# A change to a kernel

A Trainium2 kernel in raw Bass. Each change is traced through the code before it is run; then its result is given, and at the end why.

## The inputs

From the reference program:

~~~python
kernel_name = 'mk_macaron_d2_jaxref_r8_e40b61'
~~~

The reference program's inputs, by name, type and shape:

~~~text
L0_attn_x: float32 [4, 1024, 128]
L0_attn_wq: float32 [128, 16, 64]
L0_attn_bq: float32 [16, 64]
L0_attn_wk: float32 [128, 16, 64]
L0_attn_bk: float32 [16, 64]
L0_attn_wv: float32 [128, 16, 64]
L0_attn_bv: float32 [16, 64]
L0_attn_wo: float32 [16, 64, 128]
L0_attn_bo: float32 [128]
L0_ffn_Wq: float32 [128, 128]
L0_ffn_Wk_c: float32 [128, 32]
L0_ffn_Wv_c: float32 [128, 32]
L0_ffn_Wk: float32 [32, 128]
L0_ffn_Wv: float32 [32, 128]
L0_ffn_Wo: float32 [128, 128]
L0_ffn_W_shared_in: float32 [128, 512]
L0_ffn_W_shared_out: float32 [256, 128]
L0_ffn_W1_shared: float32 [128, 512]
L0_ffn_W2_experts: float32 [8, 256, 128]
L0_ffn_Wg_gate: float32 [128, 2]
L0_ffn_We_gate: float32 [128, 8]
L0_ffn_group_bias: float32 [2]
L0_ffn_expert_bias: float32 [8]
L0_ffn_norm1_w: float32 [128]
L0_ffn_norm2_w: float32 [128]
L1_attn_W_qkv: float32 [128, 3072]
L1_attn_b_qkv: float32 [3072]
L1_attn_W_out: float32 [1024, 128]
L1_attn_b_out: float32 [128]
L1_ffn_gate_w: float32 [14, 128]
L1_ffn_w1: float32 [14, 128, 256]
L1_ffn_b1: float32 [14, 256]
L1_ffn_w2: float32 [14, 256, 128]
L1_ffn_b2: float32 [14, 128]
~~~

## The kernel

This version passes the check below. Parts that the changes do not touch are left out, as marked.

~~~python
from contextlib import ExitStack
from itertools import count
import numpy as np
import concourse.bass as bass
from concourse import mybir
F32 = mybir.dt.float32
BF16 = mybir.dt.bfloat16
ALU = mybir.AluOpType
ACT = mybir.ActivationFunctionType
AX = mybir.AxisListType
P = 128
BATCH, SEQ, D = 4, 1024, 128
TOKENS = BATCH * SEQ
BT = 512
# ... lines 15 to 17 left out
HALVES = SEQ // BT
H0, DH = 16, 8
GH = 4
NG = H0 // GH
PARTS = 3
# ... lines 23 to 25 left out
VW = 32
KT = SEQ // P
# ... lines 28 to 32 left out
MAXT = 30
assert MAXT >= (2 * SEQ + E1 * (P - 1)) // P
LN_EPS, RMS_EPS, LIN_EPS = 1e-5, 1e-6, 1e-6
LOWEST = -3e38
class Chain:
    def __init__(self, engine, sem, start=0):
        self.engine, self.sem, self.start, self.n = engine, sem, start, 0
# ... lines 40 to 44 left out
    def link(self, ins):
        self.tick(ins)
        self.wait()
def bc(ap, dims):
    return bass.AP(ap.tensor, ap.offset, [list(ap.ap[0])] + [list(d) for d in dims])
def build(nc, a, out):
    SEMS.clear()
    FRONT.clear()
    with ExitStack() as ctx:
        X = ctx.enter_context(nc.sbuf_tensor("X", [P, NT + TPB, D], F32))
        XN = ctx.enter_context(nc.sbuf_tensor("XN", [P, NT, D], F32))
        XNT = ctx.enter_context(nc.sbuf_tensor("XNT", [P, TOKENS], F32))
        IDN = ctx.enter_context(nc.sbuf_tensor("IDN", [P, P], F32))
        PS = ctx.enter_context(nc.psum_tensor("PS", [P, 8, BT], F32))
        PW = ctx.enter_context(nc.sbuf_tensor("PW", [P, TPB], F32))
        scratch = dict(
            QQ=nc.dram_tensor("q_parts", [BATCH * H0, PARTS, DH, SEQ], BF16, kind="Internal").ap(),
            KK=nc.dram_tensor("k_parts", [BATCH * H0, DH, PARTS, SEQ], BF16, kind="Internal").ap(),
            V=nc.dram_tensor("v_heads", [BATCH * NG, SEQ, GH * DH], F32, kind="Internal").ap(),
# ... lines 64 to 66 left out
            O=nc.dram_tensor("o_heads", [BATCH * NG + 1, P, SEQ], F32, kind="Internal").ap(),
# ... lines 68 to 89 left out
STAGES = count()
SEMS, FRONT = [], []
def stage(nc, ctx, sems=SEMS):
    number = next(STAGES)
    def sb(name, shape, dt=F32):
        return ctx.enter_context(nc.sbuf_tensor(f"{name}_{number}", shape, dt))
    def sem(name):
        sems.append(nc.alloc_semaphore(f"{name}_{number}"))
        return sems[-1]
    return sb, sem
def clear_semaphores(nc, sems=SEMS):
    nc.clear_and_free_semaphores(list(sems))
    nc.all_engine_barrier()
    sems.clear()
def start(nc, a, g):
    X, IDN, PW = g["X"], g["IDN"], g["PW"]
    with ExitStack() as ctx:
        _, sem = stage(nc, ctx)
        loaded = sem("loaded")
        with nc.Block() as block:
            @block.sync
            def _(sp):
# ... lines 112 to 115 left out
            def _(pool):
                pool.memset(X[:, NT:NT + TPB, :], 0.0)
                pool.memset(PW[:, :], -0.5)
class LayerNorm:
    COPIES = NBLK
    def __init__(self, g, sb, sem, normalised=0, turned=0):
        self.done, self.done_turned = normalised, turned
        self.X, self.XN, self.XNT, self.IDN, self.PS, self.PW = (g[k] for k in ("X", "XN", "XNT", "IDN", "PS", "PW"))
# ... lines 124 to 141 left out
    def normalise(self, dve, n):
        u = n % 2
        dve.wait_ge(self.rstd_done, n + 1)
        for j in range(TPB):
            dve.tensor_scalar(self.XN[:, TPB * n + j, :], self.X[:, TPB * n + j, :], self.mv[:, u, j, 0:1],
                              self.rs[:, u, j:j + 1], ALU.subtract, ALU.mult).then_inc(self.normed, 1)
# ... lines 148 to 158 left out
    def turn(self, pe, n, bank):
# ... lines 160 to 163 left out
    def copy(self, act, n, bank):
        act.wait_ge(self.turned, n + 1)
        act.activation(self.XNT[:, BT * n:BT * (n + 1)], self.PS[:, bank, :], ACT.Copy).then_inc(self.copied, 1)
# ... lines 167 to 179 left out
    def tensor(self, pe, between=None):
        for n in range(NBLK):
            if n >= self.done_turned:
                if n >= 2:
                    pe.wait_ge(self.copied, n - 1)
                self.turn(pe, n, n % 2)
# ... lines 186 to 223 left out
def rope(nc, a, g, output, ln):
    with ExitStack() as ctx:
        sb, sem = stage(nc, ctx)
        buffers = dict(
            Q=sb("ra_q", [P, 2, GH, SEQ], BF16),
            K=sb("ra_k", [P, 2, GH, SEQ], BF16),
            QO=sb("ra_qo", [P, 2, GH // 2, SEQ], BF16),
            KO=sb("ra_ko", [P, 2, GH // 2, SEQ], BF16),
            VA=sb("ra_va", [P, 2, KT, GH, VW]),
            PR=sb("ra_p", [P, 2, GH, BT]),
        )
        project = Projection(a, g, sb, sem, buffers, output.ot, ln)
        rope_attention(nc, g, buffers, sb, sem, project, output)
class Projection:
    HELD = 4
    def __init__(self, a, g, sb, sem, buffers, room, ln):
# ... lines 240 to 248 left out
        self.ROT = sb("rp_rot", [P, 2, SEQ])
# ... lines 250 to 252 left out
        self.parts = sb("rp_parts", [P, self.HELD, PARTS, 2, BT], BF16)
        self.vs = sb("rp_vs", [P, self.HELD, TPB, D])
        self.ones = sb("rp_ones", [PARTS, SEQ], BF16)
        (self.s_ld, self.s_w, self.s_wt, self.s_pj, self.s_rd, self.s_pv, self.s_v, self.s_qk, self.s_high, self.s_res,
         self.s_mid, self.s_low, self.s_set, self.s_one) = (sem("rp_" + n) for n in (
# ... lines 258 to 261 left out
    SETS = 3
    def sync(self, sp, first):
# ... lines 264 to 269 left out
        sp.dma_start(self.ROT[:, :, :], a["c_rope"].rearrange("t p s -> p t s")).then_inc(self.s_ld, 16)
        for m in range(NBLK):
            b, u = divmod(m, 2)
            sp.wait_ge(self.s_v, m + 1)
            for gi in range(NG):
                sp.dma_start(g["V"][NG * b + gi, u * BT:(u + 1) * BT, :].rearrange("(j p) c -> p j c", p=P),
                             self.vs[:, m % self.HELD, :, gi * GH * DH:(gi + 1) * GH * DH]
                             ).then_inc(self.s_vst[m % self.HELD], 16)
            sp.wait_ge(self.s_low, m + 1)
            h, cols, heads = m % self.HELD, slice(u * BT, (u + 1) * BT), slice(H0 * b, H0 * (b + 1))
            for w in range(PARTS):
                sp.dma_start(g["QQ"][heads, w, :, cols], self.parts[:, h, w, 0, :]).then_inc(self.s_st[h], 16)
            sp.dma_start(g["KK"][heads, :, :, cols].rearrange("h d w s -> (h d) w s"),
                         self.parts[:, h, :, 1, :]).then_inc(self.s_st[h], 16)
            if m == 3:
                self.stored(sp, 2)
                first()
        sp.wait_ge(self.s_set, 1)
        K = self.buffers["K"]
        sp.dma_start(K[KMAX:KROWS, :, :, :].rearrange("w u j s -> w (u j) s"),
                     bc(self.ones[:, :], [[0, 2 * GH], [1, SEQ]])).then_inc(self.s_one, 16)
        sp.wait_ge(self.s_set, self.SETS)
        self.stored(sp, NBLK)
    def stored(self, sp, blocks):
        for m in range(max(0, blocks - self.HELD), blocks):
            sp.wait_ge(self.s_vst[m % self.HELD], 16 * NG * (m // self.HELD + 1))
            sp.wait_ge(self.s_st[m % self.HELD], 16 * (PARTS + 1) * (m // self.HELD + 1))
    def tensor(self, pe):
        IDN, PS, XNT = self.g["IDN"], self.g["PS"], self.g["XNT"]
        def project(m):
# ... lines 300 to 310 left out
            mm.then_inc(self.s_pv, 1)
        def between(n):
# ... lines 313 to 322 left out
            elif n >= 3:
                if n == 3:
                    pe.wait_ge(self.s_w, 6)
                project(n - 3)
        self.ln.tensor(pe, between)
        for m in range(NBLK - 3, NBLK):
            project(m)
        pe.wait_ge(self.s_rd, 2 * NBLK)
        pe.wait_ge(self.s_v, NBLK)
    def gpsimd(self, pool):
        pool.memset(self.ones[:, :], 1.0).then_inc(self.s_set, 1)
        self.ln.gpsimd(pool)
        pool.wait_ge(self.ln.normed, TPB * NBLK)
        VA = self.buffers["VA"]
        pool.memset(VA[:, :, :, :, :], 0.0).then_inc(self.s_set, 1)
        pool.wait_ge(self.s_set, 2)
        pool.memset(VA[:, :, :, :, DH:DH + 1], 1.0).then_inc(self.s_set, 1)
    def vector(self, dve, maxima):
        PS, W = self.g["PS"], self.W
        def rotate(m):
            u, cols = m % 2, slice(m % 2 * BT, (m % 2 + 1) * BT)
            if m >= 2:
                dve.wait_ge(self.s_qk, m - 1)
            for half in range(2):
                dve.wait_ge(self.s_pj, 2 * m + 1 + half)
                dve.tensor_tensor(self.t[:, u, half, :, :], PS[:, 2 + 2 * half:4 + 2 * half, :],
                                  bc(self.ROT[:, half, cols], [[0, 2], [1, BT]]), ALU.mult).then_inc(self.s_rd, 1)
        def add(m):
# ... lines 351 to 355 left out
            dve.tensor_tensor(self.qk[:, u, :, :], self.t[:, u, 0, :, :], self.t[:, u, 1, :, :], ALU.add).then_inc(self.s_qk, 1)
        def low(m):
            u, h = m % 2, m % self.HELD
            dve.wait_ge(self.s_mid, m + 1)
            dve.tensor_tensor(self.parts[:, h, 2, :, :], self.res[:, u, :, :], self.parts[:, h, 1, :, :],
                               ALU.subtract).then_inc(self.s_low, 1)
        def rest(m):
            u = m % 2
            dve.wait_ge(self.s_high, m + 1)
            if m >= 2:
                dve.wait_ge(self.s_mid, m - 1)
                dve.wait_ge(self.s_low, m - 1)
            dve.tensor_tensor(self.res[:, u, :, :], self.qk[:, u, :, :], self.parts[:, m % self.HELD, 0, :, :],
                              ALU.subtract).then_inc(self.s_res, 1)
        def between(n):
# ... lines 371 to 374 left out
            elif n == 2:
# ... lines 376 to 381 left out
                dve.tensor_scalar(wv[:, 2:4, :, 0], wv[:, 0:2, :, 1], -1.0, None, ALU.mult).then_inc(self.s_w, 1)
# ... lines 383 to 401 left out
    def scalar(self, act):
        PS, h = self.g["PS"], self.HELD
        def values(m):
            act.wait_ge(self.s_pv, m + 1)
            if m >= h:
                act.wait_ge(self.s_vst[m % h], 16 * NG * (m // h))
            act.activation(self.vs[:, m % h, :, :], PS[:, 6, :].rearrange("p (j c) -> p j c", j=TPB), ACT.Copy).then_inc(self.s_v, 1)
        def high(m):
            act.wait_ge(self.s_qk, m + 1)
            if m >= h:
                act.wait_ge(self.s_st[m % h], 16 * (PARTS + 1) * (m // h))
            act.activation(self.parts[:, m % h, 0, :, :], self.qk[:, m % 2, :, :], ACT.Copy).then_inc(self.s_high, 1)
        def mid(m):
            act.wait_ge(self.s_res, m + 1)
            act.activation(self.parts[:, m % h, 1, :, :], self.res[:, m % 2, :, :], ACT.Copy).then_inc(self.s_mid, 1)
        def between(n):
            if n >= 4:
                values(n - 4)
                high(n - 4)
            if n >= 5:
                mid(n - 5)
        self.ln.scalar(act, between)
        for m in range(NBLK - 4, NBLK):
            values(m)
            high(m)
            mid(m - 1)
        mid(NBLK - 1)
def rope_attention(nc, g, buffers, sb, sem, project, output_rows):
    IDN, PS, QQ, KK, V, O = (g[k] for k in ("IDN", "PS", "QQ", "KK", "V", "O"))
    ITERS = BATCH * NG
# ... lines 432 to 447 stand in the diff
    RING = [use for half in HALF for use in half]
    assert len(HALF) == 2 * STEPS and [len(half) for half in HALF].count(2) == len(HALF) - 2
    assert len(RING) % 3 == 0
    PRO = FIRST + BEGIN[:LATE] + [("turn", 0)] + BEGIN[LATE:]
    LAST = pairs_of(REST) + [[("turn", 1)]]
    LAST += [[]] * (len(HALF) - len(LAST))
    def halves_of(n):
        return HALF if n + 1 < ITERS else LAST
    def ring_of(n):
        return [use for half in halves_of(n) for use in half]
    def ahead(pair, k):
        return k - KT * pair
    Q, K, QO, KO, VA, PR = (buffers[k] for k in ("Q", "K", "QO", "KO", "VA", "PR"))
# ... lines 461 to 466 stand in the diff
    mp = KO[0:PH * KT, :, :, :].rearrange("p a b s -> p (a b s)")[:, 0:4 * PARTS * P].rearrange(
        "p (a b w s) -> p a b w s", a=2, b=2, w=PARTS)
    s_qk = [[sem(f"ra_qk{p}_loaded{u}") for u in range(2)] for p in range(2)]
    s_mr = [[sem(f"ra_max_rows{p}_{u}") for u in range(2)] for p in range(2)]
    s_vl = [sem(f"ra_v_loaded{u}") for u in range(2)]
# ... lines 472 to 479 stand in the diff
    TURNED = {use[1]: h // 2 + 1 for h, half in enumerate(HALF) for use in half if use[0] == "turn"}
    def turn_of(t, pair):
        n = t - 1 + pair
        if n < 0:
            return PRO.index(("turn", pair))
        return len(PRO) + len(RING) * n + ring_of(n).index(("turn", pair))
    def behind(s, pair, u):
# ... lines 487 to 492 stand in the diff
        for pair in pairs:
            rows, half = slice(VW * PH * pair, VW * PH * (pair + 1)), (pair + h + 1) % 2
            engine.dma_start(O[n + (1 if pair < h else 0), rows, half * BT:(half + 1) * BT],
                             ot[rows, h, :]).then_inc(done, 16)
    with nc.Block() as block:
        @block.sync
        def _(sp):
            def load(n, pair, u):
                for j in range(PH * pair, PH * (pair + 1)):
                    k, q = KK[GH * n + j, :, :, :], QQ[GH * n + j, :, :, :]
                    sp.dma_start(K[0:STK, u, j, :], bass.AP(k.tensor, k.offset, [
                        [0, PARTS], [SEQ, PARTS * DH], [1, SEQ]])).then_inc(s_qk[pair][u], 16)
                    sp.dma_start(Q[0:STK, u, j, :], bass.AP(q.tensor, q.offset, [
                        [SEQ, PARTS * DH], [0, PARTS], [1, SEQ]])).then_inc(s_qk[pair][u], 16)
                k, q = KK[GH * n + PH * pair + 1, :, :, :], QQ[GH * n + PH * pair + 1, :, :, :]
                sp.dma_start(KO[ODD, u, pair, :], bass.AP(k.tensor, k.offset, [
# ... lines 509 to 514 stand in the diff
                sp.wait_ge(s_mp, ready)
                for i in range(PARTS):
                    sp.dma_start(Q[KMAX + i:KMAX + i + 1, u, PH * pair:PH * (pair + 1), :].rearrange(
                        "o j (t p) -> o (j t) p", p=P), mp[:, pair, u, i, :]).then_inc(s_mr[pair][u], 16)
            def first():
                load(0, 0, 0)
                load(0, 1, 0)
                values(0, 0)
            project.sync(sp, first)
            max_rows(1, 0, 0)
            for it in range(ITERS // 2):
                for u in range(2):
                    n = 2 * it + u
                    last = n + 1 == ITERS
                    if not last:
                        if n:
                            sp.wait_ge(s_st[0], ahead(0, STEPS * n))
                        load(n + 1, 0, 1 - u)
                    max_rows(2 * n + 2, 1, u)
                    if not last:
                        if n:
                            sp.wait_ge(s_st[1], ahead(1, STEPS * n + KT))
                        load(n + 1, 1, 1 - u)
                        sp.wait_ge(s_va, n + 1)
                        values(n + 1, 1 - u)
                        max_rows(2 * n + 3, 0, 1 - u)
            sp.wait_ge(project.s_low, NBLK)
            for b in range(output_rows.HELD // 2):
                output_rows.stored(sp, b)
                for n in (2 * b, 2 * b + 1):
                    output_rows.load(sp, n)
            store(sp, ITERS, 0)
            store(sp, ITERS, 1, (1,))
            for pair in range(2):
                for u in range(2):
                    sp.wait_ge(s_mr[pair][u], 16 * PARTS * ITERS // 2)
        @block.gpsimd
# ... lines 552 to 583 stand in the diff
                        queries, keys = Q[EVEN, u, PH * pair, :], K[EVEN, u, PH * pair, :]
                    pe.matmul(PS[:, 5 + number % 3, :], queries[:, t * P:(t + 1) * P], keys[:, h * BT:(h + 1) * BT],
                              start=True, stop=True).then_inc(s_tile, 1)
            def scores(n, s, pair, u):
                ub, step = behind(s, pair, u)
                if ahead(pair, STEPS * n + s):
                    pe.wait_ge(s_exp[pair], ahead(pair, STEPS * n + s))
                for j in (PH * pair, PH * pair + 1):
                    mm = pe.matmul(PS[:, j, :], K[0:KROWS, ub, j, (step % KT) * P:(step % KT + 1) * P],
                                   Q[0:KROWS, ub, j, (step // KT) * BT:(step // KT + 1) * BT], start=True, stop=True)
                mm.then_inc(s_st[pair], 1)
            def weigh(s, u, pairs=(0, 1)):
                for pair in pairs:
                    ub, step = behind(s, pair, u)
                    for j in (PH * pair, PH * pair + 1):
                        mm = pe.matmul(PS[VW * j:VW * (j + 1), 4, :], VA[:, ub, step % KT, j, :], PR[:, s % 2, j, :],
                                       start=(s % KT == 0), stop=(s % KT == KT - 1),
                                       skip_group_check=True)
                mm.then_inc(s_pv, 1)
# ... lines 603 to 611 stand in the diff
            pe.wait_ge(s_qk[0][0], 16 * LOADS)
# ... lines 613 to 619 stand in the diff
            for it in range(ITERS // 2):
                for u in range(2):
                    n = 2 * it + u
                    done = 0
                    for s in range(STEPS):
                        for pair in range(2):
                            if s == KT * pair:
                                pe.wait_ge(s_mr[pair][u], 16 * PARTS * (it + 1))
                            if n or s >= KT * pair:
                                scores(n, s, pair, u)
                            if pair == 0:
                                done = rings(n, u, it, done, 2 * s)
                        if s % KT == 1 and n + s > 1:
                            pe.wait_ge(s_of, 2 * n + s // KT)
                        if s == 1:
                            pe.wait_ge(s_va, n + 1)
                        if n or s:
                            weigh((s - 1) % STEPS, u if s else 1 - u, (0, 1) if n or s > KT else (0,))
                        done = rings(n, u, it, done, 2 * s + 1)
            for s in range(KT):
                scores(ITERS, s, 1, 0)
                if s == 1:
                    pe.wait_ge(s_of, 2 * ITERS)
                weigh((s - 1) % STEPS, 0 if s else 1, (1,) if s else (0, 1))
            pe.wait_ge(s_exp[1], ahead(1, STEPS * ITERS + KT))
            weigh(KT - 1, 0, (1,))
        @block.scalar
        def _(act):
            def values(u, loads):
                act.wait_ge(s_vl[u], loads)
                act.activation(VA[:, u, :, :, 0:DH], vc[:, u, :, :].rearrange("p t (j d) -> p t j d", j=GH),
                               ACT.Copy).then_inc(s_va, 1)
            def exps(n, s, pair):
                k = STEPS * n + s
                act.wait_ge(s_st[pair], ahead(pair, k) + 1)
                if k >= 2:
                    act.wait_ge(s_pv, k - 1)
                act.activation(PR[:, s % 2, PH * pair:PH * (pair + 1), :], PS[:, PH * pair:PH * (pair + 1), :],
                               ACT.Exp, scale=float(DH) ** -0.5).then_inc(s_exp[pair], 1)
            def negate(t, pair):
                number, rows, passes = turn_of(t, pair), PS[0:PH * KT, 5 + turn_of(t, pair) % 3, 0:P], 2 * t + pair
# ... lines 661 to 681 stand in the diff
                    for s in range(STEPS):
                        if s == TURNED[1]:
# ... lines 684 to 689 stand in the diff
                        if s % KT == 0 and n + s:
                            output(n, s // KT, slice(0, P if n else VW * PH))
                        if s == KT + 4 and n + 1 < ITERS:
                            values(1 - u, 16 * (it + 1 + u))
            for s in range(KT):
                exps(ITERS, s, 1)
                if s == 0:
                    output(ITERS, 0)
            output(ITERS, 1, slice(VW * PH, P))
# ... lines 699 to 718 stand in the diff
                for i, use in enumerate(ring_of(n)):
                    read(len(PRO) + len(RING) * n + i, use)
def broadcast_rows(ap, parts, n):
    return bass.AP(ap.tensor, ap.offset, [[0, parts], [1, n]])
def top2(dve, ch, p, w, lower, t1, t2, rank, n, e, part=None):
    def axes(ap, d):
        return bc(ap, [[e, n], d[0], d[1]])
    mine, other = axes(p, ([1, e], [0, e])), axes(p, ([0, e], [1, e]))
    if part != 1:
        ch.tick(dve.tensor_tensor(t1, other, mine, ALU.is_gt))
        ch.link(dve.tensor_tensor(t2, other, mine, ALU.is_equal))
        ch.link(dve.tensor_tensor(t2, t2, bc(lower, [[0, n], [e, e], [1, e]]), ALU.mult))
    if part != 0:
        ch.link(dve.tensor_tensor(t1, t1, t2, ALU.add))
        ch.link(dve.tensor_reduce(rank, t1, AX.X, ALU.add))
        ch.link(dve.scalar_tensor_tensor(w, rank, 1.5, p, ALU.is_lt, ALU.mult))
def ffn0(nc, a, g, output, coming, next_norm):
    X, XN, XNT, IDN, PS, PW = (g[k] for k in ("X", "XN", "XNT", "IDN", "PS", "PW"))
# ... lines 737 to 743 left out
    assert len(UNITS) == TPB
    HT = NT // 2
# ... lines 746 to 757 left out
    with ExitStack() as ctx:
        sb, sem = stage(nc, ctx)
# ... lines 760 to 763 left out
        n2 = sb("f0_n2", [P, D])
# ... lines 765 to 805 left out
        s_d, s_e, s_c, s_up, s_sg, s_h, s_dn, s_sh, s_ac, s_y, s_ss, s_ms, s_r, s_z, s_n2, s_x = (
            sem("e0_" + n) for n in ("differences", "exps", "chain", "up_done", "silu_done", "hidden", "down_done", "shared_done", "combined",
# ... lines 808 to 810 left out
        with nc.Block() as block:
            @block.sync
            def _(sp):
# ... lines 814 to 818 left out
                sp.dma_start(n2[:, :], broadcast_rows(a["L0_ffn_norm2_w"], P, D)).then_inc(s_ew, 16)
# ... lines 820 to 831 left out
            def _(pe):
# ... lines 833 to 845 left out
                def project(n):
# ... lines 847 to 876 left out
                for k in range(NBLK + 3):
# ... lines 878 to 883 left out
                    if 1 <= k <= NBLK:
                        project(k - 1)
# ... lines 886 to 899 left out
                def fill(n, j):
                    if front is None:
                        for b, i in hosted(TURNS, n, j):
# ... lines 903 to 907 left out
                            next_norm.turn(pe, m, SPARE)
                        return
                    for b, (kind, i) in hosted(FILL, n, j):
# ... lines 911 to 915 left out
                        if kind == "x":
                            front.turn(pe, uses[-1][1], SPARE, front.s_turned)
# ... lines 918 to 946 left out
            def _(dve):
                def normalise(n):
                    u, heads = n % 2, PS[:, 0:TPB, :].rearrange("p j (h c) -> p (j h) c", c=VW)
                    dve.wait_ge(s_o, n + 1)
                    dve.reciprocal(rc[:, u, :], heads[:, :, DH]).then_inc(s_rc, 1)
# ... lines 952 to 954 left out
                    dve.tensor_tensor(sa[:, u, :, :].rearrange("p j (h d) -> p (j h) d", d=DH), heads[:, :, 0:DH],
                                      bc(rc[:, u, :], [[1, TPB * H0], [0, DH]]), ALU.mult).then_inc(s_sa, 1)
# ... lines 957 to 963 left out
                def mean(n):
                    u = n % 2
                    dve.wait_ge(s_ssa, n + 1)
                    dve.tensor_scalar(msa[:, u, :], ssa[:, u, :], 1.0 / D, RMS_EPS, ALU.mult, ALU.add).then_inc(s_msa, 1)
# ... lines 968 to 980 left out
                def differences(half):
                    tiles = slice(HT * half, HT * (half + 1))
# ... lines 983 to 1005 left out
                def hidden(n, i):
                    dve.wait_ge(s_sg, len(UNITS) * n + i + 1)
                    dve.tensor_tensor(hT[:, n % 2, i, :], sg[:, i % 2, :], PS[:, 5 + 2 * (i % 2), :], ALU.mult).then_inc(s_h, 1)
# ... lines 1009 to 1033 left out
                dve.tensor_scalar(n2[:, :], n2[:, :], 0.5, None, ALU.mult).then_inc(s_n2, 1)
# ... lines 1035 to 1038 left out
                for n in range(NBLK):
                    u = n % 2
                    ch.wait()
                    for j in range(TPB):
# ... lines 1043 to 1046 left out
                        for x in range(E0):
# ... lines 1048 to 1051 left out
                            dve.scalar_tensor_tensor(
                                acc[:, j, :], PS[:, x // EB, x % EB * D:(x % EB + 1) * D], W[:, TPB * n + j, x:x + 1],
                                acc[:, j, :] if x else XN[:, TPB * n + j, :], ALU.mult, ALU.add).then_inc(s_ac, 1)
# ... lines 1055 to 1068 left out
                    dve.tensor_scalar(ms[:, :], ss[:, :], 1.0 / D, RMS_EPS, ALU.mult, ALU.add).then_inc(s_ms, 1)
                    dve.wait_ge(s_r, n + 1)
                    dve.wait_ge(s_x, n)
                    for j in range(TPB):
                        dve.scalar_tensor_tensor(z[:, j, :], y[:, j, :], r[:, j:j + 1], n2[:, :],
                                                 ALU.mult, ALU.mult).then_inc(s_z, 1)
# ... lines 1075 to 1081 left out
            def _(pool):
# ... lines 1083 to 1101 left out
            def _(act):
# ... lines 1103 to 1108 left out
                def copy_back(n):
# ... lines 1110 to 1112 left out
                    act.activation(saT[:, n % 2, :], PS[:, 4, :], ACT.Copy).then_inc(s_T, 1)
                def copy_rows(n):
                    act.wait_ge(s_x1T, n + 1)
                    act.activation(XNT[:, BT * n:BT * (n + 1)], PS[:, banks(n)[0], :], ACT.Copy).then_inc(s_xt, 1)
# ... lines 1117 to 1150 left out
                for n in range(NBLK):
# ... lines 1152 to 1171 left out
                    for j in range(TPB):
                        act.activation(sq[:, j, :], y[:, j, :], ACT.Square, accum_out=ss[:, j:j + 1]).then_inc(s_ss, 1)
class LinearWeights:
# ... lines 1175 to 1185 left out
        self.rows = sb("la_rows", [P, NP, VW])
        self.blocks = sb("la_blocks", [P, P])
        self.s_w = sem("la_weights")
    def sync(self, sp):
# ... lines 1190 to 1198 left out
        sp.dma_start(self.rows[:, :, :], self.a["c_rows"]).then_inc(self.s_w, 16)
        sp.dma_start(self.blocks[:, :], self.a["c_blocks"]).then_inc(self.s_w, 16)
def linear_attention(nc, a, g, ln, next_norm, weights):
    X, XN, XNT, IDN, PS = (g[k] for k in ("X", "XN", "XNT", "IDN", "PS"))
# ... lines 1203 to 1211 left out
    with ExitStack() as ctx:
        sb, sem = stage(nc, ctx)
        w = weights
        wq, wk, wv, wo, bq, bv, bo, bk, sel, rows, blocks, s_w = (
# ... lines 1216 to 1239 left out
        def keys(t):
            return 2 * (t % 2) if t else 4
        with nc.Block() as block:
            @block.sync
            def _(sp):
# ... lines 1245 to 1252 left out
            def _(pe):
# ... lines 1254 to 1306 left out
                def project(b, k):
# ... lines 1308 to 1386 left out
            def _(act):
# ... lines 1388 to 1425 left out
            def _(pool):
# ... lines 1427 to 1444 left out
            def _(dve):
# ... lines 1446 to 1461 left out
                def scale(b, c, p):
# ... lines 1463 to 1528 left out
class Front:
# ... lines 1530 to 1582 left out
        u, X = m % 2, self.g["X"]
# ... lines 1584 to 1592 left out
        u, X, XN = m % 2, self.g["X"], self.g["XN"]
# ... lines 1594 to 1597 left out
    PARTS = 9
    def route(self, dve, b, part):
        ch = Chain(dve, self.s_c, self.links)
        p, p2, eq, o1, o2, pos, gs, gr = (t[:, :, :] if len(t.shape) == 3 else t[:, :] for t in (
            self.p, self.p2, self.eq, self.o1, self.o2, self.pos, self.gs, self.gr))
        desc, above, number = self.rc[:, 0:E1], self.rc[:, E1:E1 + KT], self.rc[0:1, E1 + KT:E1 + KT + MAXT]
        per, first = [[1, KT], [0, E1]], bc(desc, [[0, KT], [1, E1]])
# ... lines 1605 to 1679 left out
    def turn(self, pe, m, bank, signal):
# ... lines 1681 to 1723 left out
def ffn1(nc, a, g, front, BEGIN, filled, out=None, next_norm=None):
    X, XN, XNT, IDN, PS, GT, YT = (g[k] for k in ("X", "XN", "XNT", "IDN", "PS", "GT", "YT"))
    FT = F1 // P
    B1, B2 = front.B1, front.B2
    TILES = BATCH * MAXT
# ... lines 1729 to 1732 left out
    HEADS = [MAXT * b + sum(CHUNKS[:c]) for b in range(BATCH) for c in range(NC)]
# ... lines 1734 to 1738 left out
    ORDER = [("send", 2), ("fetch", 0), ("send", 3), ("fetch", 1), ("fetch", 2), ("fetch", 3)]
# ... lines 1740 to 1742 left out
    USES = sorted((BEGIN[b] + at, b, kind, i) for b in BEGIN for kind, ats in FILL.items() for i, at in enumerate(ats)
# ... lines 1744 to 1755 left out
    LOADS = {3: (0,), 4: (1, 2), 5: (3, 4), 6: (5, 6, 7)}
    TURN = {HEADS[c] // 2 - 3: c for c in range(2, len(HEADS))}
    with ExitStack() as ctx:
        sb, sem = stage(nc, ctx)
# ... lines 1760 to 1774 left out
        with nc.Block() as block:
            @block.sync
            def _(sp):
                def rows(tensors, c):
                    b = c // NC
                    first = HEADS[c] - MAXT * b
# ... lines 1781 to 1811 left out
            def _(pe):
                def routing(k):
                    for at, (pair, b, kind, i) in enumerate(USES):
                        if pair == k:
                            if at:
                                _, b0, kind0, i0 = USES[at - 1]
# ... lines 1818 to 1824 left out
                def turn(c):
# ... lines 1826 to 1875 left out
            def _(act):
# ... lines 1877 to 1910 left out
            def _(pool):
# ... lines 1912 to 1933 left out
            def _(dve):
# ... lines 1935 to 1963 left out
                def combine(b, j):
# ... lines 1965 to 1971 left out
                    if j % TPB == TPB - 1:
                        rows = slice(j - TPB + 1, j + 1)
# ... lines 1974 to 2005 left out
def causal(nc, a, g, front, ln):
    X, XNT, IDN, PS = (g[k] for k in ("X", "XNT", "IDN", "PS"))
    ITERS = BATCH * NP
    STEPS = [(qc, kt) for qc in range(HALVES) for kt in range(TPB * (qc + 1))]
    NS = len(STEPS)
    FIRST = [STEPS.index((qc, 0)) for qc in range(HALVES)]
    SLOTS = 4
    EARLY = [("t", t, 0) for t in range(TPB)]
    LATE = [[("t", t, c) for t in range(TPB, KT)] for c in range(HALVES)]
# ... lines 2015 to 2017 left out
    RING = [
# ... lines 2019 to 2028 left out
        if use[0] in "zy":
# ... lines 2030 to 2042 left out
        return 2 if use[0] in "ty" else 1
# ... lines 2044 to 2058 left out
    with ExitStack() as ctx:
        sb, sem = stage(nc, ctx)
# ... lines 2061 to 2068 left out
        rows = sb("ca_rows", [P, P], BF16)
        ones = sb("ca_ones", [P, HD])
        Q = sb("ca_q", [P, 2, SEQ])
        K = sb("ca_k", [P, 2, SEQ])
# ... lines 2073 to 2075 left out
        VA = sb("ca_v", [P, 2, KT, P])
        PR = sb("ca_p", [P, SLOTS, 2, BT])
# ... lines 2078 to 2082 left out
        mh = sb("ca_mh", [P, 2 * KT, HALVES])
        m = sb("ca_m", [P, 2 * KT])
        nr = sb("ca_nr", [2 * KT, P])
        mp = sb("ca_mp", [2 * KT, PARTS, P], BF16)
# ... lines 2087 to 2093 left out
        s_mr = [sem(f"ca_max_rows{u}") for u in range(2)]
        s_zd = sem("ca_z_stored")
        s_zt = [sem(f"ca_z_turned{qc}") for qc in range(HALVES)]
        s_bank = [sem(f"ca_bank_read{i}") for i in range(3)]
        HEADS = [slice(HD * h, HD * (h + 1)) for h in range(2)]
        SETS = 2
        reads, counts = [], [0, 0, 0]
        for (_, use), num in NUMBER.items():
# ... lines 2102 to 2104 left out
        def been_read(num):
            return reads[num]
# ... lines 2107 to 2109 left out
        with nc.Block() as block:
            @block.sync
            def _(sp):
# ... lines 2113 to 2152 left out
            def _(pe):
                def fill(n, use):
# ... lines 2155 to 2169 left out
                    elif kind == "t":
                        _, t, c = use
# ... lines 2172 to 2201 left out
                def scores(n, s):
# ... lines 2203 to 2208 left out
                    queries = slice(qc * BT + off, (qc + 1) * BT)
# ... lines 2210 to 2277 left out
            def _(act):
# ... lines 2279 to 2337 left out
            def _(pool):
# ... lines 2339 to 2380 left out
            def _(dve):
# ... lines 2382 to 2398 left out
                def read(n, use):
# ... lines 2400 to 2412 left out
                    elif kind == "t":
                        _, t, c = use
# ... lines 2415 to 2428 left out
                    elif kind == "m":
                        rows = PS[0:2 * KT, 5 + num % 3, 0:P]
# ... lines 2431 to 2496 left out
def constants():
# ... lines 2498 to 2502 left out
    rows = np.zeros((P, NP, VW), np.float32)
# ... lines 2504 to 2539 left out
~~~

## The check

Each version is built for the chip and then run in the instruction-level simulator with its race detector on. The run must end, and the outputs must be finite and agree with the reference within bounds. A version can fail by a data race, a semaphore race, a deadlock, NaN or inf, wrong values, a read of memory that it has not written, or a refusal by the build. The simulator fills memory that was never written with NaN and refuses most reads of bytes that still belong to an earlier tile.

## Change 1, to the kernel above

~~~diff
--- before.py
+++ after.py
@@ -432,16 +432,26 @@
     STEPS = HALVES * KT
     PH = GH // 2
     TILES = PH * KT * HALVES
-    LOADS = PH * 2 + 2
+    LOADS = PH * 2 + 7
     HD2 = P // 2
     MROWS = 2 * PARTS * DH
     EVEN, ODD = slice(0, MROWS), slice(HD2, HD2 + MROWS)
     LATE = 4
     def pairs_of(uses):
         return [list(uses[i:i + 2]) for i in range(0, len(uses), 2)]
-    REST = [(1, c) for c in range(TILES // 2, TILES)]
-    FIRST = [(0, c) for c in range(TILES)]
-    BEGIN = [(1, c) for c in range(TILES // 2)]
+    ORDER, DOUBLED = (0, 1, 2, 5, 3, 6, 4, 7), (5, 6, 7)
+    assert sorted(DOUBLED) == list(range(min(DOUBLED), KT))
+    def tiles_of(pair):
+        tiles = []
+        for t in ORDER:
+            if t in DOUBLED:
+                tiles += [("difference", pair, t), ("tile", pair, t, 0, 1), ("larger", pair, t), ("tile", pair, t, 1, 1)]
+            else:
+                tiles += [("tile", pair, t, h, odd) for h in range(HALVES) for odd in range(PH)]
+        return tiles
+    FIRST = tiles_of(0)
+    BEGIN, REST = tiles_of(1)[:TILES // 2], tiles_of(1)[TILES // 2:]
+    ENDS = (FIRST[-1], REST[-1])
     HALF = pairs_of(REST + FIRST + BEGIN)
     HALF[(TILES // 2 + LATE) // 2 - 1].append(("turn", 1))
     HALF[(TILES // 2 + TILES + LATE) // 2 - 1].append(("turn", 0))
@@ -461,6 +471,12 @@
     vc = sb("ra_vc", [P, 2, KT, GH * DH])
     ot = project.ROT[:, :, 0:BT]
     mh = sb("ra_mh", [P, 2, PH * KT, HALVES])
+    over = project.ROT[:, :, BT:SEQ]
+    KW, LOW = PARTS * DH, slice(HD2 // 2, HD2)
+    QD = QO[0:HD2, :, :, :]
+    KD = KO[0:HD2, :, :, :].rearrange("p a b s -> p (a b s)")[:, 4 * PARTS * P:4 * PARTS * P + 4 * BT].rearrange(
+        "p (u pair s) -> p u pair s", u=2, pair=2)
+    DCOLS = slice(min(DOUBLED) * P, SEQ)
     m = sb("ra_m", [P, 2, PH * KT])
     nm = sb("ra_nm", [PH * KT, P])
     nr = sb("ra_nr", [PH * KT, P])
@@ -472,8 +488,9 @@
     s_st = [sem(f"ra_scores_ready{p}") for p in range(2)]
     s_exp = [sem(f"ra_exp_done{p}") for p in range(2)]
     s_os = output_rows.s_os
-    s_va, s_tile, s_mx, s_neg, s_mp, s_pv, s_of, s_ch = (
-        sem("ra_" + n) for n in ("v_ready", "tile_ready", "m_ready", "m_negated", "m_parts", "pv_done", "o_free", "chain"))
+    s_low, s_flip = sem("ra_lowest"), sem("ra_keys_flipped")
+    s_va, s_tile, s_mx, s_mp, s_pv, s_of, s_ch = (
+        sem("ra_" + n) for n in ("v_ready", "tile_ready", "m_ready", "m_parts", "pv_done", "o_free", "chain"))
     s_bank = [sem(f"ra_bank_read{i}") for i in range(3)]
     def been_read(number):
         return s_bank[number % 3], number // 3 + 1
@@ -487,6 +504,9 @@
         if pair == 0:
             return u, s
         return (u if s >= KT else 1 - u), (s - KT) % STEPS
+    DIFFERENCES = [i for i, use in enumerate(PRO) if use[0] == "difference"]
+    for n in range(ITERS):
+        DIFFERENCES += [len(PRO) + len(RING) * n + i for i, use in enumerate(ring_of(n)) if use[0] == "difference"]
     def store(engine, n, h, pairs=(0, 1)):
         done = output_rows.s_last if n == ITERS else s_os[h]
         engine.wait_ge(s_of, 2 * n + h)
@@ -509,6 +529,18 @@
                     [0, 2], [SEQ, PARTS * DH], [1, SEQ]])).then_inc(s_qk[pair][u], 16)
                 sp.dma_start(QO[ODD, u, pair, :], bass.AP(q.tensor, q.offset, [
                     [SEQ, 2 * DH], [0, PARTS], [1, SEQ]])).then_inc(s_qk[pair][u], 16)
+                k, q = KK[GH * n + PH * pair, :, :, :], QQ[GH * n + PH * pair, :, :, :]
+                halves = KD[:, u, pair, :].rearrange("(h r) s -> h r s", h=HALVES)
+                sp.dma_start(halves[:, 0:KW, :], bass.AP(k.tensor, k.offset, [
+                    [BT, HALVES], [SEQ, KW], [1, BT]])).then_inc(s_qk[pair][u], 16)
+                sp.dma_start(halves[:, KW:KW + DH, :], bass.AP(k.tensor, k.offset, [
+                    [BT, HALVES], [PARTS * SEQ, DH], [1, BT]])).then_inc(s_qk[pair][u], 16)
+                queries, first = QD[:, u, pair, DCOLS].rearrange("(h r) s -> h r s", h=HALVES), q.offset + DCOLS.start
+                for h in range(HALVES):
+                    sp.dma_start(queries[h, 0:KW, :], bass.AP(q.tensor, first, [
+                        [SEQ, DH], [0, PARTS], [1, SEQ - DCOLS.start]])).then_inc(s_qk[pair][u], 16)
+                sp.dma_start(queries[:, KW:KW + DH, :], bass.AP(q.tensor, first + DH * SEQ, [
+                    [0, HALVES], [SEQ, DH], [1, SEQ - DCOLS.start]])).then_inc(s_qk[pair][u], 16)
             def values(n, u):
                 sp.dma_start(vc[:, u, :, :], V[n].rearrange("(t p) c -> p t c", p=P)).then_inc(s_vl[u], 16)
             def max_rows(ready, pair, u):
@@ -552,32 +584,47 @@
         def _(pool):
             ch = Chain(pool, s_ch)
             def split(t, pair):
-                u, passes = t % 2, 2 * t + pair
-                pool.wait_ge(s_neg, passes + 1)
+                u = t % 2
                 pool.wait_ge(*been_read(turn_of(t, pair)))
+                if t >= 2:
+                    pool.wait_ge(s_mr[pair][u], 16 * PARTS * (t // 2))
+                ch.link(pool.tensor_copy(mp[:, pair, u, 0, :], nm[:, :]))
                 ch.link(pool.tensor_tensor(nr[:, :], nm[:, :], mp[:, pair, u, 0, :], ALU.subtract))
                 ch.link(pool.tensor_copy(mp[:, pair, u, 1, :], nr[:, :]))
                 pool.tensor_tensor(mp[:, pair, u, 2, :], nr[:, :], mp[:, pair, u, 1, :], ALU.subtract).then_inc(s_mp, 1)
+            def flip(n, pair):
+                pool.wait_ge(s_qk[pair][n % 2], 16 * LOADS * (n // 2 + 1))
+                keys = KD[LOW, n % 2, pair, :]
+                pool.tensor_scalar(keys, keys, -1.0, None, ALU.mult).then_inc(s_flip, 1)
             project.gpsimd(pool)
+            flip(0, 0)
+            flip(0, 1)
             split(0, 0)
             for n in range(ITERS):
                 if n:
                     store(pool, n, 0)
+                if n + 1 < ITERS:
+                    flip(n + 1, 0)
                 split(n, 1)
                 store(pool, n, 1, (0, 1) if n else (0,))
                 if n + 1 < ITERS:
+                    flip(n + 1, 1)
                     split(n + 1, 0)
         @block.tensor
         def _(pe):
-            def ring(number, use, n2, u):
+            def ring(number, use, n2, u, n):
                 if number >= 3:
                     pe.wait_ge(*been_read(number - 3))
                 if use[0] == "turn":
                     pe.wait_ge(s_mx, n2)
                     pe.transpose(PS[0:PH * KT, 5 + number % 3, 0:P], m[:, use[1], :], IDN[:, :]).then_inc(s_tile, 1)
+                elif use[0] == "difference":
+                    _, pair, t = use
+                    pe.wait_ge(s_flip, 2 * n + pair + 1)
+                    pe.matmul(PS[:, 5 + number % 3, :], QD[:, u, pair, t * P:(t + 1) * P], KD[:, u, pair, :],
+                              start=True, stop=True).then_inc(s_tile, 1)
                 else:
-                    pair, c = use
-                    t, h, odd = c // (PH * HALVES), c // PH % HALVES, c % PH
+                    pair, t, h, odd = use[1:] if use[0] == "tile" else use[1:] + (1, 0)
                     if odd:
                         queries, keys = QO[ODD, u, pair, :], KO[ODD, u, pair, :]
                     else:
@@ -603,9 +650,9 @@
             def rings(n, u, it, done, half):
                 for use in halves_of(n)[half]:
                     if use in (FIRST[0], BEGIN[0]):
-                        pe.wait_ge(s_qk[use[0]][1 - u], 16 * LOADS * (it + 1 + u))
+                        pe.wait_ge(s_qk[use[1]][1 - u], 16 * LOADS * (it + 1 + u))
                     ring(len(PRO) + len(RING) * n + done, use,
-                         2 * n + 2 if use[1] == 1 else 2 * n + 3, u if use in REST else 1 - u)
+                         2 * n + 2 if use[1] == 1 else 2 * n + 3, u if use in REST else 1 - u, n if use in REST else n + 1)
                     done += 1
                 return done
             project.tensor(pe)
@@ -613,7 +660,7 @@
             for i, use in enumerate(PRO):
                 if use == BEGIN[0]:
                     pe.wait_ge(s_qk[1][0], 16 * LOADS)
-                ring(i, use, 1, 0)
+                ring(i, use, 1, 0, 0)
             pe.wait_ge(project.s_set, project.SETS)
             pe.wait_ge(project.s_one, 16)
             pe.wait_ge(s_va, 1)
@@ -661,21 +708,27 @@
                 act.wait_ge(s_tile, number + 1)
                 if passes:
                     act.wait_ge(s_mp, passes)
-                if t >= 2:
-                    act.wait_ge(s_mr[pair][t % 2], 16 * PARTS * (t // 2))
-                act.activation(nm[:, :], rows, ACT.Copy, scale=-1.0).then_inc(s_neg, 1)
-                act.wait_ge(s_neg, passes + 1)
-                act.activation(mp[:, pair, t % 2, 0, :], rows, ACT.Copy, scale=-1.0).then_inc(s_bank[number % 3], 1)
+                act.activation(nm[:, :], rows, ACT.Copy, scale=-1.0).then_inc(s_bank[number % 3], 1)
             def output(n, h, rows=slice(0, P)):
                 act.wait_ge(s_pv, STEPS * n + KT * h)
                 if 2 * n + h >= 3:
                     act.wait_ge(s_os[h], 32 * n - (32, 16)[h])
                 act.activation(ot[rows, h, :], PS[rows, 4, :], ACT.Copy).then_inc(s_of, 1)
+            def over_zero(number):
+                i = DIFFERENCES.index(number)
+                act.wait_ge(s_tile, number + 1)
+                if i >= 2:
+                    act.wait_ge(*been_read(DIFFERENCES[i - 2] + 2))
+                act.activation(over[:, i % 2, :], PS[:, 5 + number % 3, :], ACT.Relu).then_inc(s_bank[number % 3], 1)
             project.scalar(act)
             act.wait_ge(project.s_set, project.SETS)
             act.wait_ge(project.s_rd, 2 * NBLK)
-            negate(0, 0)
-            values(0, 16)
+            for i, use in enumerate(PRO):
+                if use[0] == "difference":
+                    over_zero(i)
+                elif use[0] == "turn":
+                    negate(0, 0)
+                    values(0, 16)
             for it in range(ITERS // 2):
                 for u in range(2):
                     n = 2 * it + u
@@ -684,6 +737,9 @@
                             negate(n, 1)
                         elif s == TURNED[0] and n + 1 < ITERS:
                             negate(n + 1, 0)
+                        for use in halves_of(n)[2 * s]:
+                            if use[0] == "difference":
+                                over_zero(len(PRO) + len(RING) * n + ring_of(n).index(use))
                         for pair in range(2):
                             if n or s >= KT * pair:
                                 exps(n, s, pair)
@@ -699,20 +755,28 @@
         @block.vector
         def _(dve):
             def read(number, use):
-                if use[0] == "turn":
+                if use[0] in ("turn", "difference"):
                     return
-                pair, c = use
-                t, h, odd = c // (PH * HALVES), c // PH % HALVES, c % PH
+                pair, tile = use[1], PS[:, 5 + number % 3, :]
                 dve.wait_ge(s_tile, number + 1)
-                dve.tensor_reduce(mh[:, pair, KT * odd + t, h:h + 1], PS[:, 5 + number % 3, :],
-                                  AX.X, ALU.max).then_inc(s_bank[number % 3], 1)
-                if c == TILES - 1:
+                if use[0] == "larger":
+                    t = use[2]
+                    dve.wait_ge(*been_read(number - 2))
+                    dve.tensor_tensor_reduce(tile, tile, over[:, DIFFERENCES.index(number - 2) % 2, :], 1.0, LOWEST,
+                                             ALU.add, ALU.max, accum_out=mh[:, pair, t, 1:2]).then_inc(s_bank[number % 3], 1)
+                else:
+                    t, h, odd = use[2:]
+                    dve.tensor_reduce(mh[:, pair, KT * odd + t, h:h + 1], tile,
+                                      AX.X, ALU.max).then_inc(s_bank[number % 3], 1)
+                if use in ENDS:
                     for k in range(3):
                         dve.wait_ge(*been_read(number - k))
                     dve.tensor_reduce(m[:, pair, :], mh[:, pair, :, :], AX.X, ALU.max).then_inc(s_mx, 1)
             def maxima(first, last):
                 for i in range(first, last):
                     read(i, PRO[i])
+            dve.memset(mh[:, :, :, :], LOWEST).then_inc(s_low, 1)
+            dve.wait_ge(s_low, 1)
             project.vector(dve, maxima)
             maxima(12, len(PRO))
             for n in range(ITERS):
~~~

### Trace

1. Hunks in order.
- Constants: `LOADS` 6 to 11; `ORDER`, `DOUBLED`, `tiles_of`, `ENDS`. Uses become tagged tuples.
- Buffers: `over` is ROT columns 512:1024. `QD` is QO rows 0:64. `KD` is KO rows 0:64, flat columns 1536:3584. `DCOLS` is 640:1024.
- Semaphores: `s_neg` leaves; `s_low` and `s_flip` arrive. `DIFFERENCES` lists ring numbers.
- Sync: five more DMAs per `load`.
- Pool: `split` makes part 0 from `nm`; `flip` negates `KD` rows 32:64.
- PE: a difference matmul, with `n` passed to `ring`.
- ACT: shorter `negate`; `over_zero` in the prologue and main loop.
- DVE: `mh` memset, `larger` through `tensor_tensor_reduce`, and `ENDS`.

2. Do the ring sizes hold? Five plain t give 20 uses and three doubled t give 12, so each pair has 32. `REST + FIRST + BEGIN` is 64 uses in 32 halves. Turns are added at halves 9 and 25, so RING is 66, divisible by 3, with two halves of three. PRO has 49 entries with its turn at 36. All three asserts hold.

3. Does 11 match the DMAs? Four K/Q loads, two KO/QO, two `KD`, two from `for h in range(HALVES)` and one last `QD` make 11. `flip(n, pair)` waits 176*(n//2+1), and so does PE.

4. Contents. For `KD`, `[BT, HALVES], [SEQ, KW]` puts d*3+w of key half h in rows 32h..32h+23; the second DMA puts part 0 of d in rows 32h+24..32h+31. For `QD`, `[SEQ, DH], [0, PARTS]` puts query part 0 of d three times, then part 1 from `first + DH * SEQ`. The dot product is q0(k0+k1+k2)+q1k0 per half. `LOW` is rows 32:64, so the product is S0-S1. Relu plus the `larger` tile (h=1, even head) gives max(S0,S1), short of tiny terms. That number is only the softmax offset shared by the whole row, so small differences cancel. All 64 rows are filled, in columns 640:1024 for t=5,6,7.

5. Do the new buffers overlap others? `mp` holds rows 0:16, columns 0:1536; `KD` starts at 1536 and ends at 3584 of 4096. ODD is rows 64:112. `over` is the half of ROT that `ot` does not use, and ACT waits `project.s_rd, 2 * NBLK` before its first write. Whether Projection parks scratch in QO or KO is on left-out lines.

6. Address form of the new loads. `KD[:, u, pair, :].rearrange("(h r) s -> h r s")` followed by `halves[:, 0:KW, :]` has dim 0 stepping 32 partitions, count 2, and dim 1 stepping one partition, count 24. Likewise `halves[:, KW:KW + DH, :]` and `queries[:, KW:KW + DH, :]`. The Trainium skill's DMA page says that an SBUF-side pattern whose non-leading dim steps whole partitions builds and runs, but on silicon is applied inside one partition's row. If the simulator follows that, `KD` rows 1..23 stay unwritten and reading such rows fails the check. If it resolves patterns by flat partition*row indexing, as the SBUF page describes such a pattern being read, the rows land as intended. The printed lines do not settle it. This stays open as the main risk.

7. Flip order on Pool: (0,0), (0,1), then inside n: (n+1,0), `split(n,1)`, (n+1,1), `split(n+1,0)`. The count 2n+pair+1 fits. PE passes `n if use in REST else n + 1`: FIRST at n=0 waits 3 and BEGIN waits 4. At n=15 the REST differences wait 32, the final count. `flip(1,0)` needs `load(1,0,1)`, which sync issues after `max_rows(1,0,0)`, itself fed by `split(0,0)`. No cycle. At middle n=5, `load(6,0,0)` waits `s_st[0]` 80; `flip(6,0)` follows, and PE meets that difference at half 14 (s=7).

8. Can a load overwrite `KD` that is still needed? `load(n+1,1,1-u)` waits `s_st[1]` at 16n, reached after `scores(n,7,1)`. The (n-1, pair 1) differences were in halves 2 and 6 of iteration n-1 or earlier, and PE completes matmuls in order.

9. ACT placement. In the main loop `over_zero` is called only for `halves_of(n)[2*s]`. REST differences are at indices 4 and 12, halves 2 and 6. FIRST 12, 20, 28 are halves 14, 18, 22. BEGIN 12 is half 30. All are even, so none is missed. PRO differences are 12, 20, 28 and 45. DVE runs `maxima(12, ...)` after the projection, so the first twelve are plain tiles of t=0,1,2, assuming the unseen call stops at 12.

10. Slot reuse in `over`. The wait is `been_read(DIFFERENCES[i - 2] + 2)`. Is the larger tile always two later? Turns fall after BEGIN[3] and FIRST[3], in the last iteration after the end of REST, never inside a doubled group, so yes. DVE waits `been_read(number - 2)`, ACT's increment after the Relu, before reading.

11. `s_bank` mixes ACT and DVE increments. PE waits `been_read(number-3)` before each matmul in that bank, and its reader waits `s_tile`, so increments on one semaphore are ordered. Banks 5 to 7 have one accessor each at a time. The in-place `larger` write ends before its increment.

12. PE against ACT at step s: the difference in half 2s follows `scores(n,s,0)`, which needs only earlier exps. Its bank depends on DVE, or at most an older ACT read. No deadlock.

13. `split` without `s_neg`: `nm` completes before the bank increment that Pool awaits. The wait `s_mp, passes` protects `nm` and `nr`. The mp slot is guarded by `s_mr` at 48*(t//2), and the next max_rows needs this split's `s_mp`. `ch.link` orders part 0 before the subtraction.

14. `mh` column 0 of doubled even t is never tiled; the memset gives LOWEST behind `s_low`. At ENDS, t=7 is last in both lists. The last three entries are tile, larger, tile, and `been_read(number-k)` covers them. `m` reads written values.

15. Operand rules: `larger` has one PSUM input and one SBUF input, with an fp32 PSUM output. Pool touches only SBUF. The difference matmul uses K=64 bf16 rows from partition 0 with 512 outputs, one bank.

16. Weighing: ordering, counts, ring numbers and arithmetic close. The riskiest new access is the partition-stepping `KD`/`QD` load of step 6. Its completion is closed by `s_qk` and `flip`, but its addressing depends on how the simulator resolves such a pattern. If it does not resolve flat, the first failure would be unwritten `KD` memory read by `flip`. The forecast leans to a pass, with that reservation.

Verdict before the run: it passes the check (chance of passing: 62 in 100).

### Result

The version was refused by the build.

~~~text
AssertionError: Cannot rearrange SBTensorHandle or PSumTensorHandle across different partitions
  line 555, in _: project.sync(sp, first)
  line 286, in sync: first()
  line 552, in first: load(0, 0, 0)
  line 533, in load: halves = KD[:, u, pair, :].rearrange("(h r) s -> h r s", h=HALVES)
~~~

## Trying a fix

The message refuses `halves = KD[:, u, pair, :].rearrange("(h r) s -> h r s", h=HALVES)`, reached through `first()` and `load(0, 0, 0)`. That line, added by the change, splits the 64 partitions of `KD` into two axes. Step 6 doubted this access, but only for how its addresses would resolve; the view itself cannot be built. `queries` splits the partitions of `QD` in the same way and would be refused next. The repair has to fill each 32-row half through plain partition slices: 24 rows, then 8. Four loads per half make eight, added to the four K/Q and two KO/QO loads, so `LOADS` must be 14, which both `flip` and the tensor engine multiply by 16. Only the DRAM side takes the half's key offset, `h * BT`.

~~~diff
--- before.py
+++ after.py
@@ -433,5 +433,5 @@
     PH = GH // 2
     TILES = PH * KT * HALVES
-    LOADS = PH * 2 + 7
+    LOADS = PH * 2 + 2 + 4 * HALVES
     HD2 = P // 2
     MROWS = 2 * PARTS * DH
@@ -531,15 +531,15 @@
                     [SEQ, 2 * DH], [0, PARTS], [1, SEQ]])).then_inc(s_qk[pair][u], 16)
                 k, q = KK[GH * n + PH * pair, :, :, :], QQ[GH * n + PH * pair, :, :, :]
-                halves = KD[:, u, pair, :].rearrange("(h r) s -> h r s", h=HALVES)
-                sp.dma_start(halves[:, 0:KW, :], bass.AP(k.tensor, k.offset, [
-                    [BT, HALVES], [SEQ, KW], [1, BT]])).then_inc(s_qk[pair][u], 16)
-                sp.dma_start(halves[:, KW:KW + DH, :], bass.AP(k.tensor, k.offset, [
-                    [BT, HALVES], [PARTS * SEQ, DH], [1, BT]])).then_inc(s_qk[pair][u], 16)
-                queries, first = QD[:, u, pair, DCOLS].rearrange("(h r) s -> h r s", h=HALVES), q.offset + DCOLS.start
+                first = q.offset + DCOLS.start
                 for h in range(HALVES):
-                    sp.dma_start(queries[h, 0:KW, :], bass.AP(q.tensor, first, [
+                    r = (KW + DH) * h
+                    sp.dma_start(KD[r:r + KW, u, pair, :], bass.AP(k.tensor, k.offset + h * BT, [
+                        [SEQ, KW], [1, BT]])).then_inc(s_qk[pair][u], 16)
+                    sp.dma_start(KD[r + KW:r + KW + DH, u, pair, :], bass.AP(k.tensor, k.offset + h * BT, [
+                        [PARTS * SEQ, DH], [1, BT]])).then_inc(s_qk[pair][u], 16)
+                    sp.dma_start(QD[r:r + KW, u, pair, DCOLS], bass.AP(q.tensor, first, [
                         [SEQ, DH], [0, PARTS], [1, SEQ - DCOLS.start]])).then_inc(s_qk[pair][u], 16)
-                sp.dma_start(queries[:, KW:KW + DH, :], bass.AP(q.tensor, first + DH * SEQ, [
-                    [0, HALVES], [SEQ, DH], [1, SEQ - DCOLS.start]])).then_inc(s_qk[pair][u], 16)
+                    sp.dma_start(QD[r + KW:r + KW + DH, u, pair, DCOLS], bass.AP(q.tensor, first + DH * SEQ, [
+                        [SEQ, DH], [1, SEQ - DCOLS.start]])).then_inc(s_qk[pair][u], 16)
             def values(n, u):
                 sp.dma_start(vc[:, u, :, :], V[n].rearrange("(t p) c -> p t c", p=P)).then_inc(s_vl[u], 16)
~~~

Every new destination is a contiguous partition slice, so no view divides partitions, and the rows filled are the 64 that the matmul reads. `LOADS` is 2*2 + 2 + 4*2 = 14, equal to the loads issued. No memory or semaphore is added. The build stopped in the sync block, so later blocks are untried: the argument form of `tensor_tensor_reduce` and scratch that the left-out projection lines may keep in `QO` or `KO` remain the main risks. A pass is somewhat more likely than not. Chance of passing: 66 in 100.

The patched version failed with a data race.

~~~text
RaceCondition: Serialization hazard (Pool instruction with Q7 core 2 writing SBUF partitions 32-47 then Pool instruction with Q7 core 0 writing SBUF partitions 32-47): the earlier instruction is Pool instruction #27 and engine Pool is only synchronized with Pool instructions through #26 when the current instruction issues; two Q7 cores both reading, or both writing, the same 16 SBUF partitions at the same time can corrupt data and hang the Pool engine (seen on trn2 hardware). Make the Pool engine wait for the earlier instruction's completion before it issues the current one.
Earlier instruction:
I-875 :  PL Memset wait:S[rp_set_5]>=2 out=[dt.float32@ra_va_5_set+8:[[2048, 128], [32, 64]]] mode=Const constant=1065353216  update:S[rp_set_5]++1
Current instruction:
[cut]
~~~

### A second try, on top of the first

The first fault is gone: the loads now build, and a fault that the refusal hid shows. The earlier instruction, Pool #27, is `pool.memset(VA[:, :, :, :, DH:DH + 1], 1.0)`, which raises `s_set` to 3 over 128 partitions, so core 2 writes partitions 32-47. The current instruction is cut. The next Pool computation after `project.gpsimd(pool)` is `flip(0, 0)`, added by the change, whose `KD[LOW, ...]` starts at partition 32; counted from there, core 0 writes partitions 32-47. `flip` waits only for `s_qk`, and Pool is synchronized only through #26 by `pool.wait_ge(self.s_set, 2)`. The repair is a wait for the third count, 3, before the first flip. Later splits work on rows 0:16 and every flip on rows 32:64 with the same cores, so one wait serves.

~~~diff
--- before.py
+++ after.py
@@ -598,4 +598,5 @@
                 pool.tensor_scalar(keys, keys, -1.0, None, ALU.mult).then_inc(s_flip, 1)
             project.gpsimd(pool)
+            pool.wait_ge(project.s_set, project.SETS)
             flip(0, 0)
             flip(0, 1)
~~~

Pool itself issues all three memsets that raise `s_set`, so the wait for `SETS`, 3, is satisfied without another engine and adds no cycle. It puts memset #27 before every flip. The argument form of `tensor_tensor_reduce` no longer stands open as a build risk, since the program reached the simulator. What remains is a later race on `KD`, `QD` or `over`, scratch on left-out lines, or wrong maxima. A pass is likelier than not. Chance of passing: 77 in 100.

The patched version passed the check.

The run confirms both repairs together: direct slices with `LOADS` 14 build, and the wait for `project.SETS` removes the Pool race. The second patch cures its fault and gives up only the overlap between the last `VA` memset and the first flip. The first run never tested the wait, and no run tested the wait without the slices. The patched version was not run on a chip. No printed line shows another place to mend.

## Why change 1 failed

The rule for the first fault is the builder's own: a `rearrange` on an SBTensorHandle or PSumTensorHandle may regroup free axes but may not split the partition axis. Before the change, the loads of this stage took plain partition slices, such as `K[0:STK, u, j, :]` and `QO[ODD, u, pair, :]`. The blocking was written in the DRAM-side patterns.

The second fault has another rule. Pool compute instructions do not hold the Q7 cores back from one another, and the cores are counted from the operand's start partition. Two instructions that start at different partitions can therefore put two cores on the same 16 partitions, unless Pool waits for the earlier one. The hazard is real on trn2.

Before the change, the next Pool computation was the `nr` subtraction of `split(0, 0)` on rows 0:16. It starts at partition 0, as the `VA` memset does, so one core served those rows in both and no wait was needed. `flip` starts at partition 32 and lost that protection.

On a chip. The build refuses this version, so no program exists and nothing reaches a chip.

The trace in hindsight. Step 6 stopped on the right lines and saw that dim 0 steps 32 partitions and dim 1 steps one. It then offered only two outcomes, unwritten rows or a flat reading in the simulator, and assumed that the view could be built at all. Step 16 repeated that choice and leaned to a pass.

The DMA page of the Trainium skill says that such a pattern builds and runs but mis-addresses. The builder's `rearrange` refuses this form of it earlier. The page's warning that dim 0 alone carries the partitions already spoke against writing the loads this way.

The printed code gave a contrast. `mp`, `KD` itself and the `K[KMAX:KROWS, ...]` view leave the leading SBUF axis whole and regroup only free axes. Views that merge leading axes, such as `"h d w s -> (h d) w s"` on `g["KK"]`, are on DRAM. The count of 11 in step 3 was right for that version.

Step 7 followed the order of the flips among themselves and against the loads, but not against the last memset in `project.gpsimd(pool)`. Step 15 noted that Pool touches only SBUF, and compared no start partitions. The words of step 16 that the ordering closes were therefore false: nothing ordered the last `VA` memset before `flip(0, 0)`.

To carry over. When a change adds a `rearrange` on an SBUF or PSUM tensor, check whether it splits or regroups the partition axis. This builder refuses that on an SBTensorHandle or PSumTensorHandle, so the blocking has to be done with separate partition slices or on the DRAM side. When a change adds a Pool compute instruction, compare its start partition and its rows with those of the Pool instructions before it that Pool has not waited for.
